# A change to a kernel

A Trainium2 kernel in raw Bass. Each change is traced through the code before it is run; then its result is given, and at the end why.

## The inputs

From the reference program:

~~~python
kernel_name = 'mk_decoder_preln_d2_seqx_r4_9b2c69'
~~~

The reference program's inputs, by name, type and shape:

~~~text
x: float32 [32, 112, 256]
ctx_1024: float32 [32, 375, 256]
L0_attn_Wq: float32 [256, 256]
L0_attn_bq: float32 [256]
L0_attn_Wk: float32 [256, 256]
L0_attn_bk: float32 [256]
L0_attn_Wv: float32 [256, 256]
L0_attn_bv: float32 [256]
L0_attn_Wu: float32 [256, 256]
L0_attn_bu: float32 [256]
L0_attn_Wo: float32 [256, 256]
L0_attn_bo: float32 [256]
L0_attn_scale: float32 [256]
L0_xattn_Wq: float32 [256, 256]
L0_xattn_bq: float32 [256]
L0_xattn_Wk: float32 [256, 256]
L0_xattn_bk: float32 [256]
L0_xattn_Wv: float32 [256, 256]
L0_xattn_bv: float32 [256]
L0_xattn_Wo: float32 [256, 256]
L0_xattn_bo: float32 [256]
L0_ffn_ln1_weight: float32 [256]
L0_ffn_ln1_bias: float32 [256]
L0_ffn_ln2_weight: float32 [256]
L0_ffn_ln2_bias: float32 [256]
L0_ffn_qkv_weight: float32 [512, 256]
L0_ffn_proj_weight: float32 [256, 256]
L0_ffn_router_weight: float32 [256, 8]
L0_ffn_moe_w1: float32 [8, 256, 1024]
L0_ffn_moe_w2: float32 [8, 1024, 256]
L1_attn_w_gate: float32 [512, 256]
L1_attn_w_down: float32 [256, 512]
L1_attn_w_a: float32 [256, 256]
L1_attn_w_i: float32 [256, 256]
L1_attn_w_v: float32 [256, 256]
L1_attn_decay_bias: float32 [256]
L1_attn_g_pre: float32 [256]
L1_attn_g_post: float32 [256]
L1_xattn_Wq: float32 [256, 512]
L1_xattn_Wkv: float32 [256, 1024]
L1_xattn_null_kv: float32 [2, 64]
L1_xattn_ln_q_g: float32 [512]
L1_xattn_ln_q_b: float32 [512]
L1_xattn_ln_out_g: float32 [512]
L1_xattn_ln_out_b: float32 [512]
L1_xattn_Wout: float32 [512, 256]
L1_ffn_weight_int8: int8 [256, 256]
L1_ffn_weight_scale: float32 [256, 1]
L1_ffn_bias: float32 [256]
~~~

## The kernel

This version passes the check below. Parts that the changes do not touch are left out, as marked.

~~~python
from contextlib import ExitStack, contextmanager
import concourse.bass as bass
from concourse import mybir
FP32 = mybir.dt.float32
BF16 = mybir.dt.bfloat16
I32 = mybir.dt.int32
I8 = mybir.dt.int8
ALU = mybir.AluOpType
ACT = mybir.ActivationFunctionType
AX = mybir.AxisListType
P = 128
NB, S, D = 32, 112, 256
T = 375
DC = D // P
TC, TN = 3, 125
TOK = NB * S
NT = TOK // P
NE, CAP, F = 8, 1120, 1024
ROWS = NE * CAP
@contextmanager
def semaphores(nc, prefix):
    made = []
    def sem(name):
        made.append(nc.alloc_semaphore(name=prefix + name))
        return made[-1]
    yield sem
    nc.clear_and_free_semaphores(made)
# ... lines 28 to 34 stand in the diff
            q = p - lag
            kk, pp = k + q // unroll, q % unroll
# ... lines 37 to 42 stand in the diff
        step(s // unroll, s % unroll)
    if last > first:
        with eng.Fori(first, last) as k:
            for p in range(unroll):
                step(k, p)
    for s in range(n, n + most):
        step(s // unroll, s % unroll)
class Chain:
    def __init__(self, eng, sem):
        self.eng, self.sem, self.n = eng, sem, 0
    def begin(self):
        if self.n:
            self.eng.sem_clear(self.sem)
        self.n = 0
    def link(self, ins):
        self.n += 1
        ins.then_inc(self.sem, 1)
        self.eng.wait_ge(self.sem, self.n)
def rsqrt(nc, ch, y, v, t, ti):
    ch.link(nc.vector.tensor_scalar(ti, v.bitcast(I32), 1, None, ALU.logical_shift_right))
    ch.link(nc.vector.tensor_scalar(y.bitcast(I32), ti, -1.0, float(0x5F3759DF), ALU.mult, ALU.add))
    for _ in range(3):
        ch.link(nc.vector.scalar_tensor_tensor(t, y, -0.5, y, ALU.mult, ALU.mult))
        ch.link(nc.vector.tensor_tensor(t, t, v, ALU.mult))
        ch.link(nc.vector.scalar_tensor_tensor(y, t, 1.5, y, ALU.add, ALU.mult))
class Norm:
    def __init__(self, nc, sb, name, n, rows, eps):
        self.nc, self.eps, self.rows = nc, eps, rows
        self.st = sb(f"{name}_st", [n, rows, 6])
        self.mv = sb(f"{name}_mv", [n, rows, 2])
        self.ve = sb(f"{name}_ve", [n, rows])
        self.rs = sb(f"{name}_rs", [n, rows])
        self.t = sb(f"{name}_t", [n, rows])
        self.ti = sb(f"{name}_ti", [n, rows], I32)
    def stats(self, ch, src):
        nc = self.nc
        for r in range(self.rows):
            last = nc.vector.bn_stats(self.st[:, r, :], src(r))
        ch.link(last)
        for r in range(self.rows):
            last = nc.vector.bn_aggr(self.mv[:, r, :], self.st[:, r, :])
        ch.link(last)
        self.finish(ch)
# ... lines 86 to 95 stand in the diff
class TokenRows:
    def __init__(self, nc, sb, name, eps=1e-5, parts=8):
        self.nc, self.parts = nc, parts
# ... lines 99 to 113 stand in the diff
        per = NB // self.parts
# ... lines 115 to 125 stand in the diff
        return self.x[:, b] if isinstance(b, int) else self.x[:, bass.ds(b, 1)].rearrange("s b n -> s (b n)")
    def normed(self, b, out):
        m = self.norm
        mean = m.mv[:, b, 0:1] if isinstance(b, int) else m.mv[:, bass.ds(b, 1), 0]
        scale = m.rs[:, b:b + 1] if isinstance(b, int) else m.rs[:, bass.ds(b, 1)]
        return self.nc.vector.tensor_scalar(out, self.batch(b), mean, scale, ALU.subtract, ALU.mult)
def constants(nc, keep):
# ... lines 133 to 139 left out
    c["before"] = sb("before", [P, P])
    c["first"] = sb("first", [P, NE])
# ... lines 142 to 146 left out
class ConstantsMaker:
    def __init__(self, nc, c, g, made):
        self.nc, self.c, self.g, self.made, self.n = nc, c, g, made, 0
    def link(self, ins):
        self.n += 1
        ins.then_inc(self.made, 1)
        self.g.wait_ge(self.made, self.n)
    def select(self, ap, compare, fill, base, step, length, per_partition):
        self.link(self.nc.gpsimd.affine_select(out=ap, in_=ap, compare_op=compare, fill=fill, base=base,
                                               pattern=[[step, length]], channel_multiplier=per_partition))
# ... lines 157 to 160 left out
    def first(self):
# ... lines 162 to 168 left out
    def others(self):
# ... lines 170 to 173 left out
        self.link(iota(c["first"][:], pattern=[[-1, NE]], base=NE, channel_multiplier=0, allow_small_or_imprecise_dtypes=True))
# ... lines 175 to 181 left out
def linear_attention(nc, rows, x_in, x_out, w, c):
    N2 = 2 * S
    UN = NB // 2
    with ExitStack() as own:
        sb = lambda n, s, d=FP32: own.enter_context(nc.sbuf_tensor("la_" + n, s, d))
        pb = lambda n: own.enter_context(nc.psum_tensor("la_ps_" + n, [P, 512], FP32))
        sem = own.enter_context(semaphores(nc, "la_"))
# ... lines 189 to 192 left out
        scale = sb("scale", [P, DC])
        half_scale = sb("half_scale", [P, DC])
        bvo = {m: sb("bb" + m, [S, 2, D]) for m in "vo"}
        rows.stage(sem, x_in, x_out)
        xn = sb("xn", [S, 2, D])
# ... lines 198 to 220 left out
        xb_done, xn_done, t_done, xnT_done = sem("xb_done"), sem("xn_done"), sem("t_done"), sem("xnT_done")
# ... lines 222 to 224 left out
        e_done = two("e_done")
        em_done = two("em_done")
        o_done, oT_done, sq_done, g_done, ss_done, ssc_done, y_done, r_done = (
            sem(m) for m in ("o_done", "oT_done", "sq_done", "g_done", "ss_done", "ssc_done", "y_done", "r_done"))
        x2_done = two("x2_done")
        chain = sem("chain")
        block = own.enter_context(nc.Block())
        def item(k, p):
            return 2 * k + p
        def after(k, p, eng, s, per=1, back=1):
            if isinstance(k, int) and item(k, p) < back:
                return
# ... lines 237 to 243 stand in the diff
                sp.dma_start(bias[m][:], w["b" + m].rearrange("(c p) -> p c", p=P),
                             allow_slow_non_contiguous=True).then_inc(weights, 16)
            sp.dma_start(scale[:], w["scale"].rearrange("(c p) -> p c", p=P),
                             allow_slow_non_contiguous=True).then_inc(weights, 16)
# ... lines 248 to 253 stand in the diff
                sp.dma_start(dst.rearrange("b s n -> s b n"), rows.batch(2 * item(k, p), 2)).then_inc(rows.stored, 16)
            if x_out is not None:
                pipeline(sp, UN, [(store, 2)])
                sp.wait_ge(rows.stored, 16 * UN)
        @block.gpsimd
        def _(g):
            ConstantsMaker(nc, c, g, others_made).others()
            g.wait_ge(weights, 16 * 13)
            def biased(k, p):
                g.wait_ge(xn_done, item(k, p) + 1)
                x = rows.batch(2 * item(k, p), 2)
                nc.gpsimd.tensor_tensor(x, x, bvo["o"][:], ALU.add).then_inc(xb_done, 1)
            pipeline(g, UN, [(biased, 0)])
# ... lines 267 to 277 stand in the diff
            def elu(k, p, dst, e, done, ps, b, elu_done):
                dve.wait_ge(done, item(k, p) + 1)
                ch.link(nc.vector.tensor_scalar(e[:], e[:], 1.0, -1.0, ALU.min, ALU.add))
# ... lines 281 to 284 left out
            def elu_k(k, p):
                ch.begin()
# ... lines 287 to 289 left out
            def elu_q(k, p):
                ch.begin()
# ... lines 292 to 302 left out
            def products(k, p):
# ... lines 304 to 325 left out
            def gate(k, p):
# ... lines 327 to 329 left out
                for i in range(DC):
                    last = nc.vector.scalar_tensor_tensor(gT[:, i], su[:, p, i], half_scale[:, i:i + 1], oT[:, i],
                                                          ALU.mult, ALU.mult)
                last.then_inc(g_done, 1)
            def root(k, p):
                ch.begin()
                if later(k) or p > 0:
                    dve.wait_ge(x2_done[1 - p], k + p)
                dve.wait_ge(ss_done, item(k, p) + 1)
                ch.link(nc.vector.tensor_copy(ss[:], ps_o[0:S, 2 * N2:2 * N2 + 2]))
                rsqrt(nc, ch, rr[:], ss[:], rt[:], rti[:])
# ... lines 341 to 343 left out
            def residual(k, p):
                dve.wait_ge(y_done, item(k, p) + 1)
                dve.wait_ge(ssc_done, item(k, p) + 1)
                dve.wait_ge(xb_done, item(k, p) + 1)
                for b in range(2):
                    x = rows.batch(2 * item(k, p) + b)
# ... lines 350 to 357 stand in the diff
            def transposed(k, p):
                pe.wait_ge(xn_done, item(k, p) + 1)
                after(k, p, pe, xnT_done)
                for i in range(DC):
                    for b in range(2):
                        last = nc.tensor.transpose(ps_t[:, i * N2 + b * S:i * N2 + (b + 1) * S],
                                                   xn[:, b, i * P:(i + 1) * P], c["ident"][0:S, 0:S])
# ... lines 365 to 375 left out
            def values(k, p):
                pe.wait_ge(xnT_done, item(k, p) + 1)
                if not (isinstance(k, int) and item(k, p) == 0):
                    pe.wait_ge(x2_done[1 - p], k + p)
# ... lines 380 to 384 left out
            def energy(b):
                def fn(k, p):
                    pe.wait_ge(eluk_done, item(k, p) + 1)
                    pe.wait_ge(qm_done, item(k, p) + 1)
                    for i in range(DC):
                        if not (isinstance(k, int) and item(k, p) == 0 and b == 0):
                            pe.wait_ge(em_done[i], 2 * item(k, p) + b)
                        nc.tensor.matmul(ps_e[i][0:S, 0:4 * S], kT[:, p, i, b * S:(b + 1) * S],
                                         qm[:, p, i, b].rearrange("p j n -> p (j n)"),
                                         start=True, stop=True).then_inc(e_done[i], 1)
                return fn
            def weighted(b):
                def fn(k, p):
                    pe.wait_ge(vs_done, item(k, p) + 1)
                    after(k, p, pe, oT_done)
                    after(k, p, pe, ssc_done)
                    for i in range(DC):
                        pe.wait_ge(em_done[i], 2 * item(k, p) + b + 1)
                        for j in range(4):
                            last = nc.tensor.matmul(ps_o[32 * j:32 * j + 32, i * N2 + b * S:i * N2 + (b + 1) * S],
                                                    v_s[:, p, b, i * P + 32 * j:i * P + 32 * j + 32], en[:, i, j],
                                                    start=True, stop=True, skip_group_check=True)
                        last.then_inc(r_done, 1)
                return fn
            def output(k, p):
# ... lines 410 to 419 left out
                        last = nc.tensor.matmul(ps_v[0:S, b * D:(b + 1) * D], gT[:, i, b * S:(b + 1) * S],
                                                wt["o"][:, i], start=i == 0, stop=i == DC - 1)
                last.then_inc(y_done, 1)
            project_q, project_k, project_u = (project("q", ps_q, eluq_done, q_done), project("k", ps_k, eluk_done, k_done),
                                               project("u", ps_u, ub_done, u_done))
            pipeline(pe, UN, [(energy(0), 1), (transposed, 0), (weighted(0), 1), (energy(1), 1), (project_q, 0),
                              (weighted(1), 1), (project_k, 0), (project_u, 0), (output, 1), (values, 0)])
        @block.scalar
        def _(act):
            def copy_t(k, p):
                act.wait_ge(t_done, item(k, p) + 1)
                after(k, p, act, v_done)
# ... lines 432 to 440 left out
            def gates(k, p):
                act.wait_ge(u_done, item(k, p) + 1)
                after(k, p, act, su_done)
                for i in range(DC):
                    last = nc.scalar.activation(th_u[:, i], ps_u[:, i * N2:(i + 1) * N2], ACT.Tanh,
                                                bias=half_bu[:, i:i + 1], scale=0.5)
# ... lines 447 to 450 left out
            def values(k, p):
                act.wait_ge(vb_done, item(k, p) + 1)
                after(k, p, act, vs_done)
                nc.scalar.activation(th_v[:], v_b[:], ACT.Tanh, scale=0.5).then_inc(tv_done, 1)
            def squares(k, p):
                act.wait_ge(r_done, 4 * item(k, p) + 4)
                after(k, p, act, g_done)
                nc.scalar.activation(oT[:].rearrange("p c n -> p (c n)"), ps_o[:, 0:2 * N2], ACT.Copy).then_inc(oT_done, 1)
                act.wait_ge(oT_done, item(k, p) + 1)
                after(k, p, act, ss_done)
                nc.scalar.activation(sq[:], oT[:], ACT.Square).then_inc(sq_done, 1)
            act.wait_ge(weights, 16 * 13)
            exp_q = exp(e_q, ps_q, bias["q"], q_done, eq_done, eluq_done)
            exp_k = exp(e_k, ps_k, bias["k"], k_done, ek_done, eluk_done)
            pipeline(act, UN, [(copy_t, 0), (exp_q, 0), (squares, 1), (exp_k, 0), (gates, 0), (values, 0)])
def cross_attention(nc, rows, x_in, ctx, x_out, w, c):
    H, DH = 16, 16
# ... lines 468 to 471 left out
    with ExitStack() as own:
        sb = lambda n, s, d=FP32: own.enter_context(nc.sbuf_tensor("ca_" + n, s, d))
        sem = own.enter_context(semaphores(nc, "ca_"))
# ... lines 475 to 481 left out
        xn = sb("xn", [S, D])
# ... lines 483 to 489 left out
        rs = sb("rs", [TN, TC, H])
# ... lines 491 to 493 left out
        rows.stage(sem, x_in, x_out)
# ... lines 495 to 499 left out
        xn_done, t_done, xcT_done, kq_done, kT_done, qm_done, v_done, vb_done, qb_done = (
            sem(m) for m in ("xn_done", "t_done", "xcT_done", "kq_done", "kT_done", "qm_done", "v_done", "vb_done", "qb_done"))
# ... lines 502 to 505 left out
        chain = sem("chain")
        def n(k, p):
            return 2 * k + p
        def after(k, p, eng, s):
            if not (isinstance(k, int) and n(k, p) == 0):
                eng.wait_ge(s, n(k, p))
        block = own.enter_context(nc.Block())
        @block.sync
        def _(sp):
            rows.load(sp, x_in)
# ... lines 516 to 522 left out
            def load(k, p):
                if later(k):
                    sp.wait_ge(t_done, n(k, p) - 1)
                sp.dma_start(ct[:, p], ctx[n(k, p)].rearrange("(c t) n -> t c n", c=TC)).then_inc(c_ready[p], 16)
            def store(k, p):
                sp.wait_ge(y_done, n(k, p) + 1)
                sp.dma_start(x_out[n(k, p)], rows.batch(n(k, p))).then_inc(rows.stored, 16)
            pipeline(sp, NB, [(load, 0), (store, 4)])
            sp.wait_ge(rows.stored, 16 * NB)
# ... lines 532 to 540 stand in the diff
            def values(k, p):
                dve.wait_ge(v_done, n(k, p) + 1)
# ... lines 543 to 553 left out
            def shifted(k, p):
                halves = [top(0, i, k, p) for i in range(DC)]
                after(k, p, dve, av_done[0])
                for i, (scores, low) in enumerate(halves):
# ... lines 558 to 566 left out
            def summed(t):
                def fn(k, p):
                    ch.begin()
                    dve.wait_ge(fold_done[t], n(k, p) + 1)
                    after(k, p, dve, vn_done[t])
                    ch.link(nc.vector.tensor_reduce(rs[:, t], folded[:, t], AX.X, ALU.add))
                    nc.vector.reciprocal(rs[:, t], rs[:, t]).then_inc(sum_done[t], 1)
                return fn
            def residual(k, p):
# ... lines 576 to 578 left out
            pipeline(dve, NB, [(residual, 4), (shifted, 2), (summed(2), 3), (tops(1), 2), (summed(0), 2), (norm, 0), (tops(2), 2),
                               (summed(1), 2), (values, 1)])
        @block.tensor
        def _(pe):
            pe.wait_ge(weights, 16 * 8)
            def transposed(k, p):
# ... lines 585 to 591 left out
                pe.wait_ge(xn_done, n(k, p) + 1)
                for i, bank in enumerate((bank_a, bank_b)):
                    last = nc.tensor.transpose(bank[:, T:T + S], xn[:, i * P:(i + 1) * P], c["ident"][0:S, 0:S])
                last.then_inc(t_done, 1)
            def project(k, p):
                pe.wait_ge(xcT_done, n(k, p) + 1)
                for o, bank in enumerate((bank_c, bank_a)):
                    for m, lo, hi in (("k", 0, T), ("q", T, T + S)):
                        for i in range(DC):
                            last = nc.tensor.matmul(bank[:, lo:hi], wt[m][:, i, o * P:(o + 1) * P], xcT[:, i, lo:hi],
# ... lines 602 to 633 left out
            def weighted(t):
                def fn(k, p):
                    if t == 0:
                        after(k, p, pe, y_done)
                    pe.wait_ge(vn_done[t], n(k, p) + 1)
                    for i in range(DC):
                        for j in range(4):
                            for e in range(2):
                                m = 4 * i + j
                                last = nc.tensor.matmul(bank_d[32 * j:32 * j + 32, i * S:(i + 1) * S],
                                                        vm[:, t, m, 32 * e:32 * e + 32],
                                                        es[:, t, (2 * m + e) * S:(2 * m + e + 1) * S],
                                                        start=t == 0 and i == 0 and e == 0, stop=t == TC - 1 and e == 1,
                                                        skip_group_check=True)
                    last.then_inc(av_done[t], 1)
                return fn
            def output(k, p):
# ... lines 651 to 654 left out
            pipeline(pe, NB, [(scores(0), 2), (weighted(0), 3), (transposed, 1), (weighted(1), 3), (scores(1), 2), (project, 1),
                              (weighted(2), 3), (scores(2), 2), (project_v, 1), (output, 3)])
        @block.scalar
        def _(act):
            act.wait_ge(weights, 16 * 8)
            act.wait_ge(bias_scaled, 1)
            def exps(k, p):
# ... lines 662 to 666 left out
            def exps_at(t):
                def fn(k, p):
                    after(k, p, act, av_done[t])
                    for i in range(DC):
                        act.wait_ge(neg_done[i], TC * n(k, p) + t + 1)
                        for h in range(HC):
                            a = HC * i + h
                            last = nc.scalar.activation(es[:, t, a * S:(a + 1) * S], ps_s[0:TN, 2 * i + h // 4, h % 4 * S:(h % 4 + 1) * S],
                                                        ACT.Exp, bias=nm[:, t, a:a + 1])
                        last.then_inc(freed[i], 1)
                return fn
            def copy_a(k, p):
# ... lines 679 to 681 left out
            def copy_t(k, p):
# ... lines 683 to 687 left out
            def copy_kq(k, p):
# ... lines 689 to 691 left out
                for o, bank in enumerate((bank_c, bank_a)):
                    last = nc.scalar.activation(qb[:, o], bank[:, T:T + S], ACT.Identity, bias=bias["q"][:, o:o + 1], scale=DH ** -0.5)
                last.then_inc(qb_done, 1)
                if later(k):
                    act.wait_ge(s_done[1], TC * (n(k, p) - 1))
                for o, bank in enumerate((bank_c, bank_a)):
                    last = nc.scalar.activation(kT[:, p, o], bank[:, 0:T], ACT.Identity, bias=bias["k"][:, o:o + 1])
                last.then_inc(kT_done, 1)
            pipeline(act, NB, [(exps, 2), (copy_t, 1), (exps_at(1), 2), (copy_kq, 1), (copy_a, 3), (exps_at(2), 2)])
        @block.gpsimd
        def _(g):
            nc.gpsimd.memset(vm[:], 0.0).then_inc(vm_zero, 1)
            g.wait_ge(vm_zero, 1)
            g.wait_ge(weights, 16 * 8)
            def mask_q(k, p):
# ... lines 707 to 713 left out
            def biased(k, p):
                g.wait_ge(xn_done, n(k, p) + 1)
                nc.gpsimd.tensor_tensor(rows.batch(n(k, p)), rows.batch(n(k, p)), bo[:], ALU.add).then_inc(xb_done, 1)
            def fold(t):
                def fn(k, p):
                    if t == 0:
                        g.wait_ge(exp_done[0], n(k, p) + 1)
                    else:
                        g.wait_ge(freed[1], 2 * n(k, p) + t)
                    after(k, p, g, sum_done[t])
                    heads = es[:, t].rearrange("t (h n) -> t h n", h=H)
                    nc.gpsimd.tensor_tensor(folded[:, t], heads[:, :, 0:HALF], heads[:, :, HALF:S], ALU.add).then_inc(fold_done[t], 1)
                return fn
            def normalized(t):
                def fn(k, p):
                    g.wait_ge(sum_done[t], n(k, p) + 1)
                    g.wait_ge(vb_done, n(k, p) + 1)
                    after(k, p, g, av_done[t])
                    for e in range(2):
                        pair = lambda a: a.rearrange("t (m e n) -> t m e n", e=2, n=DH)[:, :, e]
                        last = nc.gpsimd.tensor_tensor(
                            vm[:, t, :, 48 * e:48 * e + DH], pair(vb[:, p, t]),
                            rs[:, t].rearrange("t (m e) -> t m e", e=2)[:, :, e].unsqueeze(2).to_broadcast([TN, H // 2, DH]),
                            ALU.mult)
                    last.then_inc(vn_done[t], 1)
                return fn
            pipeline(g, NB, [(fold(2), 3), (normalized(2), 3), (fold(0), 2), (normalized(0), 2), (biased, 2), (fold(1), 2), (mask_q, 1),
                            (normalized(1), 2)])
def moe_attention(nc, x_in, base, hid, lg, xin, yout, w, c):
    G, DH, B = 8, 16, 4
    SEQ = P // B
    with ExitStack() as own:
        sb = lambda n, s, d=FP32: own.enter_context(nc.sbuf_tensor("ma_" + n, s, d))
        pb = lambda n: own.enter_context(nc.psum_tensor("ma_ps_" + n, [P, 512], FP32))
        sem = own.enter_context(semaphores(nc, "ma_"))
# ... lines 749 to 755 left out
        xn = sb("xn", [P, 2, D])
# ... lines 757 to 764 left out
        rs = sb("rs", [P, 2, 2 * G])
# ... lines 766 to 785 left out
        hid_done, xn_done, t_done, lnT_done, qk_done, v_done, kb_done, q_done, km_done, vz_done = (
            sem(m) for m in ("hid_done", "xn_done", "t_done", "lnT_done", "qk_done", "v_done", "kb_done", "q_done", "km_done", "vz_done"))
# ... lines 788 to 791 left out
        chain = sem("chain")
# ... lines 793 to 796 left out
        def after(k, p, eng, s, back=1):
            if not (isinstance(k, int) and n(k, p) < back):
                eng.wait_ge(s, n(k, p) - back + 1)
# ... lines 800 to 806 left out
        def _(sp):
            for i in range(7):
                if i:
                    sp.wait_ge(x_loaded, 16 * i)
                sp.dma_start(x[:, 4 * i:4 * i + 4], x_in.rearrange("(p t) n -> p t n", t=NT)[:, 4 * i:4 * i + 4]).then_inc(x_loaded, 16)
# ... lines 812 to 834 left out
        def _(dve):
            V = nc.vector
            ch = Chain(dve, chain)
            def first(k, p):
                ch.begin()
# ... lines 840 to 843 left out
                if p == 3:
                    n1.finish(ch)
                    ch.link(V.tensor_tensor(v2[:], n1.rs[:], n1.rs[:], ALU.mult))
                    ch.link(V.tensor_tensor(v2[:], v2[:], n1.mv[:, :, 1], ALU.mult))
                    ch.link(V.tensor_scalar(v2[:], v2[:], 1e-5, None, ALU.add))
                    rsqrt(nc, ch, rs2[:], v2[:], n1.t[:], n1.ti[:])
            def normed(k, p):
                n1.apply(p, at(hid, k, p), at(x, k, p)).then_inc(hid_done, 1)
            def normed_again(k, p):
                dve.wait_ge(hid_done, n(k, p) + 1)
                after(k, p, dve, t_done, 2)
                V.tensor_scalar(xn[:, p % 2], at(hid, k, p), rs2[:, p:p + 1], None, ALU.mult).then_inc(xn_done, 1)
# ... lines 856 to 869 left out
            def summed(k, p):
                ch.begin()
                dve.wait_ge(exp_done, n(k, p) + 1)
                ch.link(V.tensor_reduce(rs[:, p % 2], es[:, p % 2].rearrange("q (h n) -> q h n", n=SEQ), AX.X, ALU.add))
                V.reciprocal(rs[:, p % 2], rs[:, p % 2]).then_inc(sum_done, 1)
            def residual(k, p):
# ... lines 876 to 879 left out
            def third(k, p):
                ch.begin()
                dve.wait_ge(ha_done, n(k, p) + 1)
                n3.gather(ch, p, ha[:, p])
                if p == 3:
                    n3.finish(ch)
# ... lines 886 to 891 left out
            pipeline(dve, NT, [(mask_v, 6), (routed, 14), (largest, 7), (residual, 10), (shifted, 7), (normed, 4), (third, 10),
                               (normed_again, 4), (first, 0), (summed, 7)], 4)
        @block.tensor
        def _(pe):
# ... lines 896 to 906 left out
            def transposed(k, p):
                pe.wait_ge(xn_done, n(k, p) + 1)
# ... lines 909 to 920 left out
            def weighted(k, p):
                pe.wait_ge(pt_done, n(k, p) + 1)
                pe.wait_ge(vz_done, n(k, p) + 1)
                after(k, p, pe, aT_done)
                for g in range(B):
                    for b in range(2):
                        last = nc.tensor.matmul(ps_o[64 * b:64 * b + 64, 0:2 * P].rearrange("p (r n) -> p r n", r=2)[:, :, SEQ * g:SEQ * (g + 1)],
                                                vz[:, p, g, 64 * b:64 * b + 64], pt[:, p % 2, b, :, SEQ * g:SEQ * (g + 1)],
                                                start=g == 0, stop=g == B - 1, skip_group_check=True)
                last.then_inc(av_done, 1)
# ... lines 931 to 959 left out
            def output(k, p):
# ... lines 961 to 968 left out
        def _(act):
            act.wait_ge(weights, NW)
            def copy_t(k, p):
# ... lines 972 to 984 left out
            def copy_a(k, p):
# ... lines 986 to 996 left out
            def exps(k, p):
                act.wait_ge(sub_done, n(k, p) + 1)
                nc.scalar.activation(es[:, p % 2], es[:, p % 2], ACT.Exp, scale=DH ** -0.5).then_inc(exp_done, 1)
# ... lines 1000 to 1007 left out
        def _(g):
# ... lines 1009 to 1017 left out
            def normalized(k, p):
                g.wait_ge(sum_done, n(k, p) + 1)
                after(k, p, g, p_done, 2)
                nc.gpsimd.tensor_tensor(en[:, p % 2].rearrange("q (h n) -> q h n", n=SEQ), es[:, p % 2].rearrange("q (h n) -> q h n", n=SEQ),
                                        rs[:, p % 2].unsqueeze(2).to_broadcast([P, 2 * G, SEQ]), ALU.mult).then_inc(pn_done, 1)
            pipeline(g, NT, [(mask_k, 6), (base_x, 10), (normalized, 7)], 4)
class ContextKeys:
    H, DH, HD, HC = 8, 64, 512, 4
# ... lines 1026 to 1048 left out
class Beside:
# ... lines 1050 to 1059 left out
    PER = {"A": 2, "K": 4, "V": 3, "E": 3, "C": 1}
    def __init__(self, keys, own, name, wide, first, count, unroll):
        nc = keys.nc
        sem = own.enter_context(semaphores(nc, name))
        self.keys, self.nc, self.wide, self.first, self.count, self.unroll = keys, nc, wide, first, count, unroll
# ... lines 1065 to 1080 left out
    def after(self, k, p, eng, s, per, back=1):
        if not (isinstance(k, int) and self.n(k, p) < back):
            eng.wait_ge(s, per * (self.n(k, p) - back + 1))
# ... lines 1084 to 1090 left out
    def load(self, sp):
        self.keys.load_weights(sp, self.weights)
    def fetch(self, eng):
        def fn(k, p):
            self.after(k, p, eng, self.t_made, 2, 2)
            eng.dma_start(self.keys.ct[:, self.slot(p)], self.keys.ctx[self.batch(k, p)].rearrange("(c t) n -> t c n", c=TC)).then_inc(self.ready[self.slot(p)], 16)
        return fn
    def put(self, eng):
        def fn(k, p):
            eng.wait_ge(self.cx_read, self.n(k, p) + 1)
            eng.dma_start(self.keys.out[self.batch(k, p)], self.keys.cx[:, self.slot(p)]).then_inc(self.stored[self.slot(p)], 16)
# ... lines 1102 to 1106 left out
    def all_stored(self, eng):
        for i in range(2):
            eng.wait_ge(self.stored[i], 16 * ((self.count + 1 - i) // 2))
# ... lines 1110 to 1147 left out
    def exps_t(self, pe, *chunks):
        def fn(k, p):
            K = self.keys
            pe.wait_ge(self.k_read, 4 * self.n(k, p) + 4)
            for t in chunks:
                hi = TN + (t == TC - 1)
# ... lines 1154 to 1158 left out
    def context(self, pe):
        def fn(k, p):
# ... lines 1161 to 1164 left out
            for i in range(K.HC):
                for t in range(TC):
                    hi = TN + (t == TC - 1)
# ... lines 1168 to 1171 left out
    def copy_t(self, act):
# ... lines 1173 to 1179 left out
    def exps(self, act, *chunks):
# ... lines 1181 to 1199 left out
    def copy_e(self, act, *chunks):
        def fn(k, p):
# ... lines 1202 to 1204 left out
            for t in chunks:
                hi = TN + (t == TC - 1)
                act.wait_ge(self.e_made, 3 * self.n(k, p) + t + 1)
                self.nc.scalar.activation(K.eK[0:hi, t], self.bank(p, "E", t)[0:hi, :], ACT.Copy).then_inc(self.e_copied, 1)
# ... lines 1209 to 1233 left out
def dispatch(nc, lg, rows, slots, gates, of_batch, xin, w, w1s, w2s, ternary, keys, count, c):
    with ExitStack() as own:
        sb = lambda n, s, d=FP32: own.enter_context(nc.sbuf_tensor("ro_" + n, s, d))
        sem = own.enter_context(semaphores(nc, "ro_"))
# ... lines 1238 to 1242 left out
        ready, exp_done, tot_done, offs_done, chain, done = (
            sem(m) for m in ("shifted_ready", "exp_done", "tot_done", "offs_done", "chain", "done"))
# ... lines 1245 to 1270 left out
                    nc.tensor.matmul(offs[:], c["before"][:], cum[:, NT - 1], start=True, stop=True).then_inc(offs_done, 1)
# ... lines 1272 to 1305 left out
            ch.link(V.scalar_tensor_tensor(a[:], lg[:], 0.0, each(c["first"]), ALU.is_equal, ALU.mult))
            ch.link(V.tensor_reduce(k1[:], a[:], AX.X, ALU.max))
            ch.link(V.tensor_tensor(one1[:], each(c["first"]), over(k1), ALU.is_equal))
# ... lines 1309 to 1311 left out
            ch.link(V.tensor_tensor(a[:], a[:], each(c["first"]), ALU.mult))
            ch.link(V.tensor_reduce(k2[:], a[:], AX.X, ALU.max))
            ch.link(V.tensor_tensor(one2[:], each(c["first"]), over(k2), ALU.is_equal))
# ... lines 1315 to 1341 left out
def experts(nc, xin, yout, w1, w2, w1s, w2s, ln_w, ln_b, c):
    R2 = 2 * S
    PER = CAP // R2
    FC = F // P
    UN = NE * PER
    with ExitStack() as own:
        sb = lambda n, s, d=FP32: own.enter_context(nc.sbuf_tensor("ex_" + n, s, d))
        pb = lambda n: own.enter_context(nc.psum_tensor("ex_ps_" + n, [P, 512], FP32))
        sem = own.enter_context(semaphores(nc, "ex_"))
# ... lines 1351 to 1365 left out
        rows = lambda a: a[0:ROWS].rearrange("(u b s) n -> u s b n", b=2, s=S)
# ... lines 1367 to 1370 left out
        def after(k, p, eng, s, back=1):
            if not (isinstance(k, int) and n(k, p) < back):
                eng.wait_ge(s, n(k, p) - back + 1)
        block = own.enter_context(nc.Block())
        @block.sync
        def _(sp):
            for t, a in zip(aff, (ln_w, ln_b)):
                sp.dma_start(t[:], a.rearrange("(c p) -> p c", p=P), allow_slow_non_contiguous=True).then_inc(affine, 16)
            def load(k, p):
                if p % PER == 0 and later(k):
                    q = p // PER
                    sp.wait_ge(m2_done, n(k, p) - PER)
                    sp.dma_start(w1s[:, q], w1[2 * k + q].rearrange("(c p) f -> p c f", p=P)).then_inc(w_ready[q], 16)
                    sp.dma_start(w2s[:, q], w2[2 * k + q].rearrange("(c p) n -> p c n", p=P)).then_inc(w_ready[q], 16)
                after(k, p, sp, t_done, 2)
                sp.dma_start(xr[:, p % 2], rows(xin)[n(k, p)]).then_inc(x_ready[p % 2], 16)
# ... lines 1387 to 1390 left out
            for s in y_stored:
                sp.wait_ge(s, 16 * (UN // 2))
# ... lines 1393 to 1425 left out
        def _(act):
            act.wait_ge(affine, 32)
            def copy_t(k, p):
# ... lines 1429 to 1449 left out
def combine(nc, rows, base, slots, gates, yout, x_out, keys, at, count):
    with ExitStack() as own:
        got = own.enter_context(nc.sbuf_tensor("co_rows", [S, 2, NB, D], FP32))
        sem = own.enter_context(semaphores(nc, "co_"))
        rows.stage(sem, base, x_out)
        came = [sem(f"came{i}") for i in range(NB)]
        first, summed, chain = sem("first"), sem("summed"), sem("chain")
# ... lines 1457 to 1460 left out
        def _(sp):
            rows.load(sp, base)
            if x_out is not None:
                sp.wait_ge(summed, NB)
# ... lines 1465 to 1484 left out
        def _(dve):
            V = nc.vector
            ch = Chain(dve, chain)
            stats = rows.norm
            def sums(b):
                dve.wait_ge(rows.loaded[b // (NB // rows.parts)], 16)
                dve.wait_ge(came[b], 32)
                V.scalar_tensor_tensor(rows.x[:, b], got[:, 0, b], gates[:, 0, b:b + 1], rows.x[:, b],
                                       ALU.mult, ALU.add).then_inc(first, 1)
                dve.wait_ge(first, b + 1)
# ... lines 1495 to 1508 left out
        rows.have_stats = True
# ... lines 1510 to 1525 left out
class TernaryWeights:
# ... lines 1527 to 1530 left out
        self.scale = sb("tw_scale", [P, len(self.shape)])
    def stage(self, own, sem):
# ... lines 1533 to 1536 left out
        self.loaded, self.summed, self.totalled, self.chain = (sem(m) for m in ("tw_loaded", "tw_summed", "tw_totalled", "tw_chain"))
    def load(self, sp):
        for m in self.shape:
            sp.dma_start(self.raw[m][:], self.w[m].rearrange("(c p) n -> p c n", p=P)).then_inc(self.loaded, 16)
# ... lines 1541 to 1557 left out
        ch = self.ch
# ... lines 1559 to 1575 left out
        if step in (5, 6, 7):
# ... lines 1577 to 1580 left out
def gated_recurrence(nc, rows, x_in, x_out, w, ternary, keys, first, c):
    UN = NB // 2
# ... lines 1583 to 1586 left out
    with ExitStack() as own:
        sb = lambda n, s, d=FP32: own.enter_context(nc.sbuf_tensor("gr_" + n, s, d))
        pb = lambda n, d=FP32: own.enter_context(nc.psum_tensor("gr_ps_" + n, [P, 2048 // mybir.dt.size(d)], d))
        sem = own.enter_context(semaphores(nc, "gr_"))
# ... lines 1591 to 1594 left out
        rows.stage(sem, x_in, x_out)
# ... lines 1596 to 1650 left out
        chain = sem("chain")
        def n(k, p):
            return 4 * k + p
        def after(k, p, eng, s, back=1):
            if not (isinstance(k, int) and n(k, p) < back):
                eng.wait_ge(m[s], n(k, p) - back + 1)
        def got(k, p, eng, s):
            eng.wait_ge(m[s], n(k, p) + 1)
        side = Beside(keys, own, "gr_ck_", False, first, UN, 4)
        block = own.enter_context(nc.Block())
        row = lambda a: a.rearrange("(a n) -> a n", a=1).to_broadcast([S, D])
        pairs = lambda a: a.rearrange("(u b) s n -> u s b n", b=2)
        @block.sync
        def _(sp):
            rows.load(sp, x_in)
            for t, a in ((decay, "decay_bias"), (g_pre, "g_pre"), (g_post, "g_post")):
                sp.dma_start(t[:], row(w[a])).then_inc(const, 16)
# ... lines 1668 to 1670 left out
        def _(dve):
# ... lines 1672 to 1690 left out
            def d0(k, p):
# ... lines 1692 to 1694 left out
                rows.normed(2 * n(k, p) + 1, xl[:, 1]).then_inc(m["xl_done"], 1)
# ... lines 1696 to 1706 left out
            def integers(src, dst, s_in, s_used, s_out):
                def fn(k, p):
                    got(k, p, dve, s_in)
                    after(k, p, dve, s_used)
                    V.tensor_scalar(dst[:], src[:], -MAGIC, 127.0, ALU.add, ALU.min).then_inc(m[s_out], 1)
# ... lines 1712 to 1789 left out
        def _(pe):
            def reached(k, p, ahead, s):
                pe.wait_ge(m[s], (min(n(k, p) + ahead, UN - 1) if isinstance(k, int) else n(k, p) + ahead) + 1)
# ... lines 1793 to 1874 left out
        def _(act):
# ... lines 1876 to 1904 left out
            def values(k, p):
# ... lines 1906 to 1910 left out
            def decays(k, p):
                got(k, p, act, "za_done")
                after(k, p, act, "ai_done")
                A(eai[:, 0], za[:].rearrange("s b n -> s (b n)"), ACT.Tanh, scale=0.5).then_inc(m["ea_done"], 1)
# ... lines 1915 to 1939 left out
        def _(g):
# ... lines 1941 to 1950 left out
            def normed(k, p):
                got(k, p, g, "xl_done")
                after(k, p, g, "xr_done", 4)
                nc.gpsimd.tensor_tensor(xx[:, p], rows.batch(2 * n(k, p), 2), xl[:], ALU.add).then_inc(m["xx_done"], 1)
# ... lines 1955 to 1960 left out
def linear_cross_attention(nc, rows, context, w, c):
    H, DH, HD = 8, 64, 512
    HC = HD // P
    UN = NB // 2
    N2 = 2 * S
    with ExitStack() as own:
        sb = lambda n, s, d=FP32: own.enter_context(nc.sbuf_tensor("lc_" + n, s, d))
        pb = lambda n: own.enter_context(nc.psum_tensor("lc_ps_" + n, [P, 512], FP32))
        sem = own.enter_context(semaphores(nc, "lc_"))
# ... lines 1970 to 1974 left out
        xn = sb("xn", [S, 2, D])
# ... lines 1976 to 1997 left out
        chain = sem("chain")
        def n(k, p):
            return 2 * k + p
        def after(k, p, eng, s, back=1, per=1):
            if not (isinstance(k, int) and n(k, p) < back):
                eng.wait_ge(s, per * (n(k, p) - back + 1))
        def upto(k, p, ahead):
            return n(k, p) + ahead + 1 if not isinstance(k, int) else min(n(k, p) + ahead, UN - 1) + 1
        def got(k, p, eng, s):
            eng.wait_ge(m[s], n(k, p) + 1)
# ... lines 2008 to 2010 left out
        def _(sp):
# ... lines 2012 to 2018 left out
            def load(k, p):
                after(k, p, sp, m["o_done"], 2)
                for b in range(2):
                    for e in range(2):
                        r = slice(DH * e, DH * (e + 1))
                        sp.dma_start(cx[r, p, b, :, r], context[2 * n(k, p) + b][r]).then_inc(cx_ready[p], 16)
            pipeline(sp, UN, [(load, 2)])
        @block.vector
        def _(dve):
# ... lines 2028 to 2032 left out
            def norm(k, p):
                after(k, p, dve, m["t_done"])
                rows.normed(2 * n(k, p), xn[:, 0])
                rows.normed(2 * n(k, p) + 1, xn[:, 1]).then_inc(m["xn_done"], 1)
# ... lines 2037 to 2056 left out
            def finished(k, p):
                nqo.finish(ch)
                V.scalar_tensor_tensor(shift[:], nqo.mv[:, :, 0], -1.0, nqo.rs[:], ALU.mult, ALU.mult).then_inc(m["shift_done"], 1)
# ... lines 2060 to 2082 left out
            def residual(k, p):
# ... lines 2084 to 2089 left out
        def _(pe):
# ... lines 2091 to 2114 left out
            def output(k, p):
# ... lines 2116 to 2195 left out
def int8_projection(nc, rows, x_in, x_out, w, c):
    UN = NB // 2
    with ExitStack() as own:
        sb = lambda n, s, d=FP32: own.enter_context(nc.sbuf_tensor("ip_" + n, s, d))
        pb = lambda n, d=FP32, k=512: own.enter_context(nc.psum_tensor("ip_ps_" + n, [P, k], d))
        sem = own.enter_context(semaphores(nc, "ip_"))
# ... lines 2202 to 2206 left out
        rows.stage(sem, x_in, x_out)
# ... lines 2208 to 2222 left out
        diag_done, top_done, chain = sem("diag_done"), sem("top_done"), sem("chain")
# ... lines 2224 to 2228 left out
        def item(k, p):
            return 2 * k + p
        @block.sync
        def _(sp):
# ... lines 2233 to 2241 left out
            for p in range(2):
                sp.wait_ge(y_stored[p], 16 * (UN // 2))
# ... lines 2244 to 2276 left out
        def _(act):
            def copy_t(k, p):
# ... lines 2279 to 2284 left out
        def _(dve):
# ... lines 2286 to 2300 left out
            def quantize(k, p):
                ch.begin()
                src = h[:, bass.ds(2 * item(k, p), 2)]
# ... lines 2304 to 2381 left out
~~~

## The check

Each version is built for the chip and then run in the instruction-level simulator with its race detector on. The run must end, and the outputs must be finite and agree with the reference within bounds. A version can fail by a data race, a semaphore race, a deadlock, NaN or inf, wrong values, a read of memory that it has not written, or a refusal by the build. The simulator fills memory that was never written with NaN and refuses most reads of bytes that still belong to an earlier tile.

## Change 1, to the kernel above

~~~diff
--- before.py
+++ after.py
@@ -28,7 +28,7 @@
     nc.all_engine_barrier()
 def later(k):
     return k >= 1 if isinstance(k, int) else True
-def pipeline(eng, n, stages, unroll=2):
+def pipeline(eng, n, stages, unroll=2, loop=True):
     most = max(lag for _, lag in stages)
     def step(k, p):
         for fn, lag in stages:
@@ -37,6 +37,10 @@
             if isinstance(k, int) and not 0 <= unroll * kk + pp < n:
                 continue
             fn(kk, pp)
+    if not loop:
+        for s in range(n + most):
+            step(s // unroll, s % unroll)
+        return
     first = -(-(most + 2) // unroll)
     last = n // unroll
     for s in range(unroll * min(first, last)):
@@ -86,10 +90,19 @@
     def gather(self, ch, r, src):
         ch.link(self.nc.vector.bn_stats(self.st[:, r, :], src))
         ch.link(self.nc.vector.bn_aggr(self.mv[:, r, :], self.st[:, r, :]))
-    def finish(self, ch):
+    def finish(self, ch, lo=0, hi=None):
         nc = self.nc
-        ch.link(nc.vector.tensor_scalar(self.ve[:], self.mv[:, :, 1], self.eps, None, ALU.add))
-        rsqrt(nc, ch, self.rs[:], self.ve[:], self.t[:], self.ti[:])
+        r = slice(lo, hi)
+        ch.link(nc.vector.tensor_scalar(self.ve[:, r], self.mv[:, r, 1], self.eps, None, ALU.add))
+        rsqrt(nc, ch, self.rs[:, r], self.ve[:, r], self.t[:, r], self.ti[:, r])
+    def moments(self, ch, lo, hi, src):
+        nc = self.nc
+        for r in range(lo, hi):
+            last = nc.vector.bn_stats(self.st[:, r, :], src(r))
+        ch.link(last)
+        for r in range(lo, hi):
+            last = nc.vector.bn_aggr(self.mv[:, r, :], self.st[:, r, :])
+        ch.link(last)
     def apply(self, r, out, src):
         return self.nc.vector.tensor_scalar(out, src, self.mv[:, r, 0:1], self.rs[:, r:r + 1],
                                             ALU.subtract, ALU.mult)
@@ -99,15 +112,15 @@
         self.x = sb(name + "_x", [S, NB, D])
         self.norm = Norm(nc, sb, name + "_ln", S, NB, eps)
         self.loaded = self.stored = None
-        self.have_stats = False
+        self.have_stats = self.have_moments = False
     def stage(self, sem, x_in, x_out):
         self.loaded = [sem(f"x_loaded{i}") for i in range(self.parts)] if x_in is not None else None
         self.stored = sem("x_stored") if x_out is not None else None
-    def load(self, eng, x_in):
+    def load(self, eng, x_in, parts=None):
         per = NB // self.parts
         if not self.loaded:
             return
-        for i in range(self.parts):
+        for i in parts or range(self.parts):
             eng.dma_start(self.x[:, i * per:(i + 1) * per],
                           x_in[i * per:(i + 1) * per].rearrange("b s n -> s b n")).then_inc(self.loaded[i], 16)
     def stats(self, eng, ch):
@@ -115,11 +128,19 @@
         if self.have_stats:
             self.have_stats = False
             return
+        if self.have_moments:
+            self.have_moments = False
+            self.norm.finish(ch)
+            return
+        self.stats_of(eng, ch, 0, NB)
+    def stats_of(self, eng, ch, lo, hi):
+        per = NB // self.parts
         def row(b):
             if self.loaded and b % per == 0:
                 eng.wait_ge(self.loaded[b // per], 16)
             return self.x[:, b]
-        self.norm.stats(ch, row)
+        self.norm.moments(ch, lo, hi, row)
+        self.norm.finish(ch, lo, hi)
     def batch(self, b, count=1):
         if count > 1:
             return self.x[:, bass.ds(b, count)]
@@ -237,7 +258,7 @@
             eng.wait_ge(s, (item(k, p) - back + 1) * per)
         @block.sync
         def _(sp):
-            rows.load(sp, x_in)
+            rows.load(sp, x_in, [0])
             for m in "qkuvo":
                 sp.dma_start(wt[m][:], w["W" + m].rearrange("(c p) n -> p c n", p=P)).then_inc(weights, 16)
             for m in "qku":
@@ -248,6 +269,7 @@
             for m in "vo":
                 for b in range(2):
                     sp.dma_start(bvo[m][:, b], w["b" + m].rearrange("(a n) -> a n", a=1).to_broadcast([S, D])).then_inc(weights, 16)
+            rows.load(sp, x_in, range(1, rows.parts))
             def store(k, p):
                 sp.wait_ge(x2_done[p], k + 1)
                 dst = x_out[bass.ds(2 * item(k, p), 2)] if not isinstance(k, int) else x_out[2 * item(k, p):2 * item(k, p) + 2]
@@ -267,11 +289,18 @@
         @block.vector
         def _(dve):
             ch = Chain(dve, chain)
-            rows.stats(dve, ch)
+            first = NB // rows.parts
+            rows.stats_of(dve, ch, 0, first)
+            for b in range(2):
+                last = rows.normed(b, xn[:, b])
+            last.then_inc(xn_done, 1)
+            rows.stats_of(dve, ch, first, NB)
             dve.wait_ge(weights, 16 * 13)
             ch.link(nc.vector.tensor_scalar(half_bu[:], bias["u"][:], 0.5, None, ALU.mult))
             ch.link(nc.vector.tensor_scalar(half_scale[:], scale[:], 0.5, None, ALU.mult))
             def norm(k, p):
+                if item(k, p) == 0:
+                    return
                 after(k, p, dve, t_done)
                 rows.normed(2 * item(k, p), xn[:, 0])
                 rows.normed(2 * item(k, p) + 1, xn[:, 1]).then_inc(xn_done, 1)
@@ -350,8 +379,13 @@
                     last = nc.vector.scalar_tensor_tensor(x, ps_v[0:S, b * D:(b + 1) * D], rr[:, b:b + 1],
                                                           x, ALU.mult, ALU.add)
                 last.then_inc(x2_done[p], 1)
+            def moments(k, p):
+                ch.begin()
+                dve.wait_ge(x2_done[p], k + 1)
+                rows.norm.moments(ch, 2 * item(k, p), 2 * item(k, p) + 2, lambda b: rows.x[:, b])
             pipeline(dve, UN, [(norm, 0), (mask(0), 1), (mask(1), 1), (elu_q, 0), (masked_q, 0), (gate, 1), (root, 1),
-                               (residual, 1), (elu_k, 0), (products, 0)])
+                               (residual, 1), (elu_k, 0), (products, 0), (moments, 2)], loop=False)
+            rows.have_moments = True
         @block.tensor
         def _(pe):
             pe.wait_ge(weights, 16 * 13)
@@ -532,9 +566,9 @@
         @block.vector
         def _(dve):
             ch = Chain(dve, chain)
+            rows.stats(dve, ch)
             dve.wait_ge(weights, 16 * 8)
             nc.vector.tensor_scalar(bias["q"][:], bias["q"][:], DH ** -0.5, None, ALU.mult).then_inc(bias_scaled, 1)
-            rows.stats(dve, ch)
             def norm(k, p):
                 after(k, p, dve, t_done)
                 rows.normed(n(k, p), xn[:]).then_inc(xn_done, 1)
~~~

### Trace

1. The hunks in order.
   - `pipeline` gains `loop=True`. With `loop=False`, all `n + most` steps are unrolled.
   - `Norm.finish` gains `lo, hi` and slices `ve`, `mv`, `rs`, `t`, `ti`. `Norm.moments` is new and writes `st` and `mv`.
   - `TokenRows` gains `have_moments`. `load` gains `parts`. `stats` gains a branch on `have_moments`, and `stats_of` is split out.
   - `linear_attention`, sync: part 0 is loaded first, then the weights, then parts 1 and up.
   - `linear_attention`, vector: statistics of the first part, `xn` for item 0 with an increment of `xn_done`, then the rest. `norm` returns at item 0. A `moments` stage has lag 2, `loop=False` is passed, and `have_moments` is set.
   - `cross_attention`, vector: `rows.stats` moves ahead of the weights wait.

2. Unrolled schedule. UN = 16 and most = 2, so s runs 0..17.
   - At s=0, `moments` has q = 0-2 = -2, so kk = -1 and pp = 0: skipped by `not 0 <= unroll * kk + pp < n`.
   - At s=2, k=1, p=0, q=-2, kk=0, pp=0: item 0.
   - At s=9, k=4, p=1, q=-1, kk=3, pp=1: item 7.
   - At s=17, k=8, p=1, kk=7, pp=1: item 15. `norm` there would be item 17 and is skipped.
   - Each stage meets every item once. Increment totals match those the looping engines expect, since `norm` of item 0 is replaced by one earlier `last.then_inc(xn_done, 1)`.
   - k is always an int, so `if item(k, p) == 0` compares plain numbers.

3. Do the vector waits stay right with an int k in the middle? In `root`, item 7 (k=3, p=1) waits `x2_done[0] >= 4`, which is items 0, 2, 4, 6. Item 8 (k=4, p=0) waits `x2_done[1] >= 4`, items 1, 3, 5, 7. Those are the values the register form gives. The bodies of `mask`, `masked_q` and `products` are left out; the printed stages use k only arithmetically or through `after` and `later`.

4. Loads. The default of `parts` is 8, so per = 4.
   - `rows.load(sp, x_in, [0])` iterates over [0]; the later call iterates over 1..7. Each `loaded[i]` receives 16 once.
   - Could `parts or range(self.parts)` reload part 0? Only if `range(1, rows.parts)` is empty, with parts = 1. The `TokenRows` construction is left out; the printed default is 8.
   - The weights count is 5 matrices + 3 biases + 1 scale + 4 `bvo` transfers = 13, still matching `16 * 13`.
   - No load of parts 1..7 waits on compute, so the vector engine waiting on them cannot close a cycle.

5. Early statistics. `stats_of(dve, ch, 0, 4)` waits `loaded[0] >= 16` at b=0, then issues bn_stats for rows 0..3, a link, bn_aggr for rows 0..3, a link, and `finish(ch, 0, 4)`.
   - Its operands are `ve[:, 0:4]`, `mv[:, 0:4, 1]` and `rs[:, 0:4]`, all [112, 4]. The bitcast keeps 4-byte elements.
   - Each rsqrt operation is linked, including the last, so `normed(0)` and `normed(1)` read a finished `rs` as scalar operands. That closes the stale [P,1] operand hazard the Trainium skill describes for VectorE.
   - The second call waits `loaded[1]` at b=4 up to `loaded[7]` at b=28, and writes `rs[:, 4:32]`, disjoint from the columns `normed` reads. It takes columns 4 to 31 of `t` and `ti` too, and their last readers were linked.

6. Can GpSimd change x under the statistics? `biased(0)` now may start once `xn_done` reaches 1, while rows 4..31 are still being measured. It writes batches 0 and 1 only. Their bn_stats were linked, and both `normed` reads precede the `last.then_inc(xn_done, 1)` on the in-order VectorE queue. `biased(1)` needs `xn_done >= 2`, produced by `norm(1)` after all statistics. No overlap.

7. First use of `xn`. Nothing reads `xn` before `xn_done`. `norm(1)` overwrites it after `after(k, p, dve, t_done)`, that is t_done >= 1, after PE's transposes of item 0. Items 2 and on follow as before.

8. The `moments` stage. `dve.wait_ge(x2_done[p], k + 1)` for item 7 is `x2_done[1] >= 4`, raised by `residual` of item 7 one step earlier (s=8). Item 15 waits for 8, raised at s=16. The producer is always earlier in the same stream, so there is no hang.
   - It reads x rows 2i and 2i+1 after the residual. The later `store`, if present, only reads.
   - It overwrites `mv[:, 2i]` and `mv[:, 2i+1]`. Could a `norm` still need them? Item i's `normed` ran at step i; `norm(i+1)` waited on `t_done` for item i, which PE raises only after `xn_done`. That orders the read ahead of the write at step i+2. `norm(i+2)` at the same step reads other rows.
   - `st` rows were last read by a linked bn_aggr.
   - `rs` is not touched, so later `norm` items keep the original scales.

9. Chain semaphore. `ch.begin()` clears only after every previous link was awaited by this same engine, and `moments` ends on a linked bn_aggr. The next stage's clear follows that wait. In straight-line code the Python counter and semaphore agree. No other engine is shown waiting on `chain`.

10. Hand-over. After the last `moments`, `mv` covers 32 rows, all from post-residual x. In cross attention `stats` takes the `have_moments` branch and runs `finish(ch)` with slice(0, None), recomputing all of `rs` at full width. Earlier `rs` readers are in the previous block.
    - If cross attention loaded x afresh, this branch would skip the `loaded` waits. The call sites are left out. The new flag suits rows kept on chip with `x_in` None.
    - Could `have_stats` be true on entry to `linear_attention`, which no longer consumes it? Then cross attention would return early with old `rs`. The flag is set by `combine`; the constructor sets it False. The call order is not printed, though the functions stand in an order that puts `combine` ahead of `gated_recurrence`. Not shown as a fault.

11. Moved statistics in cross attention. `finish` needs only `mv`, not weights. The `bias["q"]` scaling still follows `wait_ge(weights, 16 * 8)`, and ScalarE still waits `bias_scaled`. If the branch were not taken, the row loads come first on sync and depend on nothing here.

12. Other callers. `n1.finish(ch)` and `nqo.finish(ch)` use the defaults and keep full width. `pipeline(..., 4)` passes unroll by position, unaffected. No buffer grows.

13. Weighing: no fault follows from the printed lines. The riskiest new access is the overwrite of `mv` and the read of x in `moments`, closed by `dve.wait_ge(x2_done[p], k + 1)` and by `after(k, p, dve, t_done)` in the intervening `norm`. The residual risk is the unseen call order around the two flags. The forecast is a pass.

Verdict before the run: it passes the check (chance of passing: 86 in 100).

### Result

The version read memory that it had not written, or went out of bounds.

~~~text
RuntimeError: Attempt to read data for sbuf tensor la_half_bu (id: 32) accessed memory that's uninitialized
~~~

## Trying a fix

The message says that `la_half_bu`, an SBUF tensor of `linear_attention`, was read before it was written. VectorE writes `half_bu[:]` after `rows.stats_of(dve, ch, first, NB)`. Its printed reader is ScalarE's `gates`, with `bias=half_bu[:, i:i + 1]`, which waits for `u_done` but not for VectorE's write. Before the change, the first `xn_done` came from `norm` of item 0, after that linked write. The new `last.then_inc(xn_done, 1)` precedes it, so TensorE can transpose and project item 0, and `gates` can run, while VectorE still measures rows 4 to 31. The write must again precede the first `xn_done`. Moving the weights wait and both scalings ahead of `normed` supplies that for every reader and keeps the early item, since TensorE waits for `16 * 13` anyway. `half_scale` is read by VectorE itself.

~~~diff
--- before.py
+++ after.py
@@ -292,11 +292,11 @@
             first = NB // rows.parts
             rows.stats_of(dve, ch, 0, first)
+            dve.wait_ge(weights, 16 * 13)
+            ch.link(nc.vector.tensor_scalar(half_bu[:], bias["u"][:], 0.5, None, ALU.mult))
+            ch.link(nc.vector.tensor_scalar(half_scale[:], scale[:], 0.5, None, ALU.mult))
             for b in range(2):
                 last = rows.normed(b, xn[:, b])
             last.then_inc(xn_done, 1)
             rows.stats_of(dve, ch, first, NB)
-            dve.wait_ge(weights, 16 * 13)
-            ch.link(nc.vector.tensor_scalar(half_bu[:], bias["u"][:], 0.5, None, ALU.mult))
-            ch.link(nc.vector.tensor_scalar(half_scale[:], scale[:], 0.5, None, ALU.mult))
             def norm(k, p):
                 if item(k, p) == 0:
~~~

The linked write of `half_bu` now precedes the first `xn_done`, and the path through the transposes, the copy and the projection carries that order to `gates`. No semaphore or count changes. The weight transfers wait for no compute, so the earlier wait cannot hang. What remains is a fault hidden behind this one: the order of calls around `have_stats` and `have_moments`, or an omitted stage that relied on the old start. The printed stages show none. Chance of passing: 86 in 100.

The patched version passed the check.

The run confirms that the fault is gone and that no second one hid behind it in this check; the patched version was not run on a chip. The patch cures the fault. It gives up `normed` of item 0 ahead of the weights wait; the early statistics stay ahead of it. The path from the transposes to `gates` rests partly on left-out lines of `project` and `copy_t`. Another place to mend is a semaphore of its own for `half_bu`, awaited by ScalarE. So it was too strict to say that the write must precede the first `xn_done`: it must be ordered before ScalarE's read, and that increment is one way to carry the order.

## Why change 1 failed

The deciding rule is from the Trainium skill's architecture page: engines run independently and only semaphores order them. In the passing kernel the first `xn_done` came from `norm`, issued after the linked write, so the increment also carried `half_bu`. ScalarE's own `act.wait_ge(weights, 16 * 13)` covers DMA loads only, and `after(...)` in `gates` is empty at item 0. A chip could use stale bytes as the tanh bias and give wrong gates (not run).

The trace in hindsight. Steps 5 to 7 took the hunk around `last.then_inc(xn_done, 1)` and asked only about the norm's own buffers, `x` and `xn`. Step 6 considered GpSimd alone as the engine set free. Step 2 treated the increment as a mere replacement ("Increment totals match"), checking the count and not what the increment had formerly followed. No step visited `half_bu`, although its write stands in the same hunk. Step 13's "no fault follows from the printed lines" is therefore false, and the riskiest access was this read of `half_bu`, not the `mv` and `x` accesses in `moments`.

Listing what VectorE wrote between the new and the old place of the first `xn_done` gives `half_bu` at once. `half_scale` is read in the printed `gate` on VectorE itself, after its link, so it was safe. The counts of steps 2, 3, 4 and 8 hold on recounting. Step 8's argument about `norm(i+1)` does not reach item 15, since there is no `norm` of item 16. The overwrite of `mv` is still ordered there: `residual` waits for `xb_done`, and `biased` raises it only after `xn_done` of that item.

To carry over. When a semaphore increment is moved earlier, list every write its engine made between the new place and the old one, and for each find the readers on other engines that had only that increment, directly or through a chain of engines, to order them.
